# A change to a kernel

A Trainium2 kernel in raw Bass. Each change is traced through the code before it is run; then its result is given, and at the end why.

## The inputs

From the reference program:

~~~python
kernel_name = 'mk_early_fusion_d1_tok_img512_r4_ea23ac'
~~~

The reference program's inputs, by name, type and shape:

~~~text
x: float32 [32, 3, 224, 224]
txt: float32 [32, 77, 128]
L0_tok_w: float32 [128, 768]
L0_tok_b: float32 [128]
L0_attn_w_qkv: float32 [384, 128]
L0_attn_b_qkv: float32 [384]
L0_attn_w_pre: float32 [8, 8]
L0_attn_w_post: float32 [8, 8]
L0_attn_w_out: float32 [128, 128]
L0_attn_b_out: float32 [128]
L0_ffn_Wg: float32 [128, 8]
L0_ffn_W1: float32 [8, 128, 512]
L0_ffn_b1: float32 [8, 512]
L0_ffn_W2: float32 [8, 512, 128]
L0_ffn_b2: float32 [8, 128]
L0_ffn_ln_g: float32 [128]
L0_ffn_ln_b: float32 [128]
L0_ffn_out_g: float32 [128]
L0_ffn_out_b: float32 [128]
~~~

## The kernel

This version passes the check below. Parts that the changes do not touch are left out, as marked.

~~~python
import numpy as np
import concourse.bass as bass
from concourse import mybir
from contextlib import ExitStack
B, C, IMG, P16 = 32, 3, 224, 16
HP = IMG // P16
TXT, D, NH, DH = 77, 128, 8, 16
NE, FH = 8, 512
NPATCH = HP * HP
N = NPATCH + TXT
R = NPATCH // 2
NT = 3
# ... lines 13 to 24 left out
TILES = (2 * B * N + NE * 127) // 128
# ... lines 26 to 29 left out
def early_fusion_kernel(nc, x, txt, w_tok, w_qkvr, b_qkr, b_v, w_pre, w_post, w_out, b_out, w_gate,
# ... lines 31 to 36 left out
    with ctx:
        def sb(name, shape, dt=f32):
            return ctx.enter_context(nc.sbuf_tensor(name, shape, dt))
# ... lines 40 to 47 left out
        wout = sb("wout", [D, D])
        bout = sb("bout", [R, D])
        wgate = sb("wgate", [D, NE])
        w1hi = sb("w1hi", [D, NE * FH], f32r)
        w1lo = sb("w1lo", [D, NE * FH], f32r)
        b1hl = sb("b1hl", [2, NE * FH], f32r)
        w2s = sb("w2s", [128, NE * FC * D])
        b2hl = sb("b2hl", [2, NE * D], f32r)
        lng = sb("lng", [D, 1])
        lnb = sb("lnb", [D, 1])
        outg = sb("outg", [R, D])
        outb = sb("outb", [R, D])
        cosT = sb("cosT", [D, 2, NP])
        idn = sb("idn", [128, 128])
        iot = sb("iot", [R, NE])
        mhalf = sb("mhalf", [R, NT])
        epsT = sb("epsT", [R, NT])
        mone = sb("mone", [R, NT])
        one3 = sb("one3", [R, NT])
        pk = sb("pk", [2, 2])
        one2 = sb("one2", [2, 128])
        ones2 = sb("ones2", [2, 128], f32r)
        cst = sb("cst", [R, 4, NT, NE])
        trf = sb("trf", [R, 2, R])
        trb = sb("trb", [R, 2, R], bf16)
        stage = sb("stage", [128, 2, 2048])
        xt = sb("xt", [KR + 1, HP * IMG])
        H0 = sb("H0", [R, NT, D])
        HB = sb("HB", [R, 2, NT, D])
        bst = sb("bst", [R, NT, 6])
        hold = sb("hold", [R, 1])
        holdp = sb("holdp", [R, 2 + UP])
        mv1 = sb("mv1", [R, NT, 2])
        rs1 = sb("rs1", [R, NT])
        xn = sb("xn", [R, NT, D])
        xnT = sb("xnT", [D, NP])
        xnR = sb("xnR", [D, 128 // RK, RK])
        rc = sb("rc", [D, 2, NP])
        rsn = sb("rsn", [D, 2, NP])
        qT = sb("qT", [D, 2, NP])
        kT = sb("kT", [D, NP])
        khi = sb("khi", [D, 2, NP], f32r)
        klo = sb("klo", [D, 2, NP], f32r)
        QR = 2
        qhi = sb("qhi", [D, QR, NP], f32r)
        qlo = sb("qlo", [D, QR, NP], f32r)
        V = sb("V", [128, FULL + 1, D])
        VP = sb("VP", [128, NH, FULL, D])
        VR = sb("VR", [128, NR, D])
        nmax = sb("nmax", [R, NH * NT])
        esum = sb("esum", [R, NH * NT])
        rsum = sb("rsum", [R, NH * NT])
        E = sb("E", [R, EB, NT, NP])
        ER = sb("ER", [R, NR, NT, 128])
        AT = sb("AT", [128, 2, FULL, NP])
        ATR = sb("ATR", [128, NR, NP])
        oT = sb("oT", [D, NP])
        H1 = sb("H1", [R, NT, D])
        mv2 = sb("mv2", [R, NT, 2])
        nr2 = sb("nr2", [R, 2, NT])
        kept = sb("kept", [R, B, 2, NT])
# ... lines 109 to 114 left out
        gl = sb("gl", [R, NT, NE])
# ... lines 116 to 132 left out
        slf = sb("slf", [R, 2, NT])
# ... lines 134 to 141 left out
        tabf = sb("tabf", [1, 4, TILES])
# ... lines 143 to 172 left out
        names = """tok_weights qkv_weights small_weights w1_loaded w2_loaded b1_loaded setup_gpsimd setup_vector vp_rest
            weights_rounded bias_steps x_loaded txt_loaded kept_h norm_kept rest av_rest tok_ps xnT_ps qk_ps v_ps h0 bn1 bn2 bn3
            stats1 stats2 stats3 rstd1 rstd1_steps xn xnT_sb hb rope qk_sb k_hi k_lo q_hi q_lo vb vp scores_ps
            max exp recip probs probsT_ps probsT_sb av_ps attn_sb proj_ps h1 rstd2 rstd2_steps y2 xhat x2T_ps
            x2T_sb gate_ps gate_sb top8 logit_gap gap_exp conf_steps masks both share_steps routed_cols rank_ps pos_steps pos_read
            slots scat0 scat1 table_steps table_ready tails row0 row1 row2 row3 xT_ps xa x_hi x_lo hidden_ps
            gelu hT_ps hT_sb out_ps out_sb cols place out0 out1 out2 out3 in0 in1 in2 in3 nr3 y3 t3
            rstd3 rstd3_steps carried residual3 c3 fin st0 st1 st2 st3"""
        S = {n: sem(n) for n in names.split()}
# ... lines 182 to 188 left out
        def behind(i, g, lag, has):
            if g < lag:
                return (i - 1, g - lag + NH) if has["res"] else None
# ... lines 192 to 194 left out
        def steps(eng, step):
            def peeled(i):
                step(i, i % 2, dict(attn=i < B, emb=i < B - 1, res=1 <= i <= B, rout=i >= 2, late=i >= 3,
                                     load=i < B - 2))
            every = dict(attn=True, emb=True, res=True, rout=True, late=True, load=True)
# ... lines 200 to 206 left out
        def slots(eng, total, stages, by_expert=()):
# ... lines 208 to 241 left out
        def _(sp):
# ... lines 243 to 252 left out
            def load_txt(b):
                if below(b, 1):
                    sp.wait_ge(S["setup_gpsimd"], 1)
                else:
                    sp.wait_ge(S["xn"], b)
                    sp.wait_ge(S["hb"], b)
# ... lines 259 to 268 left out
            def step(i, par, has):
                if has["load"]:
                    load(i + 2)
                if has["res"]:
# ... lines 273 to 278 left out
            sp.wait_ge(S["table_ready"], 1)
# ... lines 280 to 292 left out
            slots(sp, TILES, [(0, load_tile)])
# ... lines 294 to 305 left out
            def store(k, p):
                sp.wait_ge(S["fin"], k + 1)
                for t in range(NT):
                    n = R if t < 2 else TXT
                    sp.dma_start(out[k, t * R:t * R + n, :], fin[p][0:n, t, :]).then_inc(S[f"st{p}"], 16)
            slots(sp, B, [(3, load_image), (0, store)])
            for u in range(UP):
                sp.wait_ge(S[f"st{u}"], 12 * B)
        @block.gpsimd
        def _(pool):
# ... lines 316 to 319 left out
            g_.memset(mhalf[:], -0.5)
# ... lines 321 to 329 left out
            def norm1(b):
# ... lines 331 to 333 left out
                g_.tensor_tensor(rs1[:], rs1[:], mhalf[:], ALU.pow).then_inc(S["rstd1"], 1)
            def hb(b, par):
                pool.wait_ge(S["h0"], b + 1)
                pool.wait_ge(S["txt_loaded"], 16 * (b + 1))
                if not below(b, 2):
                    pool.wait_ge(S["h1"], b - 1)
                g_.tensor_tensor(HB[:, par], H0[:], bout[:].unsqueeze(1).broadcast_to([R, NT, D]),
                                 ALU.add).then_inc(S["hb"], 1)
            def rope_add(b, par, n):
                pool.wait_ge(S["rope"], 4 * b + 2 * n + 2)
                if n == 0:
                    if not below(b, 2):
                        pool.wait_ge(S["q_lo"], NH * (b - 1))
                    dst = qT[:, par]
                else:
                    if not below(b, 1):
                        pool.wait_ge(S["k_hi"], b)
                        pool.wait_ge(S["k_lo"], b)
                    dst = kT[:]
                g_.tensor_tensor(dst, rc[:, n, :], rsn[:, n, :], ALU.add).then_inc(S["qk_sb"], 1)
# ... lines 354 to 367 left out
                r, at = g * RK // 128, g * RK % 128
                if at == 0 and not below(i, 1):
                    pool.wait_ge(S["probsT_ps"], AC * (i - 1) + (AC // NR) * (r + 1))
                g_.tensor_tensor(ER[:, r, :, at:at + RK], E[:, g % EB, :, FULL * 128:FULL * 128 + RK],
                                 rsum[:, NT * g:NT * g + NT].unsqueeze(2).broadcast_to([R, NT, RK]), ALU.mult
                                 ).then_inc(S["rest"], 1)
            def norm2(b):
                st = S["rstd2_steps"]
                pool.wait_ge(S["stats2"], b + 1)
                g_.tensor_tensor(tv2[:, 0], mv2[:, :, 1], epsT[:], ALU.add).then_inc(st, 1)
                pool.wait_ge(st, 6 * b + 1)
                g_.tensor_tensor(nr2[:, 0], tv2[:, 0], mhalf[:], ALU.pow).then_inc(st, 1)
                pool.wait_ge(st, 6 * b + 2)
                g_.tensor_tensor(nm2[:], mv2[:, :, 0], nr2[:, 0], ALU.mult)
                g_.tensor_tensor(tv2[:, 1], mv2[:, :, 1], nr2[:, 0], ALU.mult).then_inc(st, 1)
                pool.wait_ge(st, 6 * b + 3)
                g_.tensor_tensor(nr2[:, 1], nm2[:], mone[:], ALU.mult).then_inc(S["rstd2"], 1)
                g_.tensor_tensor(tv2[:, 2], tv2[:, 1], nr2[:, 0], ALU.mult).then_inc(st, 1)
                pool.wait_ge(st, 6 * b + 4)
                g_.tensor_tensor(tv2[:, 0], tv2[:, 2], epsT[:], ALU.add).then_inc(st, 1)
                pool.wait_ge(st, 6 * b + 5)
                g_.tensor_tensor(rr2[:], tv2[:, 0], mhalf[:], ALU.pow).then_inc(st, 1)
            def shares(j):
                st = S["share_steps"]
                pool.wait_ge(S["gap_exp"], j + 1)
                g_.tensor_tensor(ed1[:], ed[:], one3[:], ALU.add).then_inc(st, 1)
                pool.wait_ge(st, 5 * j + 1)
# ... lines 395 to 400 stand in the diff
                pool.wait_ge(st, 5 * j + 4)
                g_.tensor_tensor(cm[:].rearrange("p k t e -> p (k t) e"), mk[:].rearrange("p k t e -> p (k t) e"),
                                 cf[:].rearrange("p k t -> p (k t)").unsqueeze(2).broadcast_to([R, 2 * NT, NE]),
                                 ALU.mult)
                g_.tensor_tensor(dd[:], ms[:], tokb[:], ALU.mult).then_inc(st, 1)
            def routed_columns(j, par):
                pool.wait_ge(S["share_steps"], 5 * j + 5)
                pool.wait_ge(S["xhat"], j + 1)
                g_.tensor_tensor(xr[:, par, :, D:D + NE], cm[:, 0], cm[:, 1], ALU.add)
                g_.tensor_tensor(xr[:, par, :, D + NE:ROW], dd[:], mk[:, 1], ALU.add)
                g_.tensor_scalar(tokb[:], tokb[:], 2.0 * N, None, ALU.add).then_inc(S["routed_cols"], 1)
            def scatter(j, par, k):
                if k == 0:
                    pool.wait_ge(S["slots"], j + 1)
                    pool.wait_ge(S["xhat"], j + 1)
                    carry_wait(par)
                for t in range(NT):
                    rows = R if t < 2 else TXT
                    g_.indirect_dma_start(
                        out=routed, out_offset=bass.IndirectOffsetOnAxis(ap=slu[0:rows, par, k, t:t + 1], axis=0),
                        in_=xr[0:rows, par, t, :], in_offset=None).then_inc(S[f"scat{par}"], 16)
            norm1(0)
            hb(0, 0)
            rope_add(0, 0, 0)
            rope_add(0, 0, 1)
            vpost(0, range(4))
            vpost_rest(0, 0)
            def step(i, par, has):
                for g in range(NH):
                    head = behind(i, g, 1, has)
                    if head:
                        rest(*head)
                    if g == 1 and has["late"]:
                        scatter(i - 3, 1 - par, 1)
                    if g == 2:
                        if has["emb"]:
                            norm1(i + 1)
                        if has["attn"]:
                            vpost(i, (4, 5))
                    if g == 3 and has["attn"]:
                        vpost(i, (6, 7))
# ... lines 442 to 461 stand in the diff
            def scatter_out(t, u):
                if not below(t, UP):
                    pool.wait_ge(S["carried"], t - UP + 1)
                pool.wait_ge(S["out_sb"], t + 1)
                pool.wait_ge(S["place"], t + 1)
                carry_wait(2 + u).then_inc(S["carried"], 1)
                g_.indirect_dma_start(
                    out=results.rearrange("n (k d) -> (n k) d", k=2),
                    out_offset=bass.IndirectOffsetOnAxis(ap=du[:, u, :], axis=0), in_=OT[:, u, :], in_offset=None,
                    bounds_check=2 * B * N - 1, oob_is_err=False).then_inc(S[f"out{u}"], 16)
            slots(pool, TILES, [(0, scatter_out)])
            def residual3(k, p):
                pool.wait_ge(S["y3"], k + 1)
                g_.tensor_tensor(H3[p], H3[p], outb[:].unsqueeze(1).broadcast_to([R, NT, D]), ALU.add
                                 ).then_inc(S["residual3"], 1)
            def norm3(k, p):
                pool.wait_ge(S["stats3"], k + 1)
                g_.tensor_tensor(rs3[:, p], mv3[:, p, :, 1], epsT[:], ALU.add).then_inc(S["rstd3_steps"], 1)
                pool.wait_ge(S["rstd3_steps"], k + 1)
                g_.tensor_tensor(rs3[:, p], rs3[:, p], mhalf[:], ALU.pow).then_inc(S["rstd3"], 1)
            slots(pool, B, [(1, residual3), (0, norm3)])
        @block.scalar
        def _(act):
            for a in range(2):
                act.dma_start(stage[:, a, :], w1[:, a * 2048:(a + 1) * 2048]).then_inc(S["w1_loaded"], 16)
            for dst, src in ((w2s, w2), (pk, pick), (tio, tiota), (tailt, tail)):
                act.dma_start(dst[:], src).then_inc(S["w2_loaded"], 16)
# ... lines 489 to 556 left out
                    last = nc.scalar.activation(y2[:, t, :], H1[:, t, :], ACT.Identity, bias=nr2[:, 1, t:t + 1],
                                                scale=nr2[:, 0, t:t + 1])
                last.then_inc(S["y2"], 1)
            def xhat(j, par):
                act.wait_ge(S["y2"], j + 1)
                act.wait_ge(S["rstd2_steps"], 6 * j + 6)
                if not below(j, 2):
                    act.wait_ge(S[f"scat{par}"], 48 * (j - par))
                for t in range(NT):
                    last = nc.scalar.activation(xr[:, par, t, 0:D], y2[:, t, :], ACT.Copy, scale=rr2[:, t:t + 1])
                last.then_inc(S["xhat"], 1)
            normedT(0)
            k_hi(0, 0)
            q_hi(0, 0, 0)
            q_hi(0, 0, 1)
            def step(i, par, has):
                for g in range(NH):
                    if has["attn"]:
                        probs(i, g)
                    head = behind(i, g, 2, has)
                    if head:
                        probsT(*head)
                        if head[1] % 4 == 3:
                            restT(head[0], head[1] // 4)
                    if g == 2 and has["res"]:
                        attn_out(i - 1)
                    if g < NH - 2 and has["attn"]:
# ... lines 584 to 590 stand in the diff
                        x2_T(i - 2)
                    if g == 3 and has["emb"]:
                        normedT(i + 1)
                    if g == 5 and has["res"]:
                        normed2(i - 1)
                    if g == 6 and has["emb"]:
                        k_hi(i + 1, 1 - par)
                    if g == 7 and has["res"]:
                        xhat(i - 1, 1 - par)
            steps(act, step)
            def affine(t, u):
                act.wait_ge(S["xT_ps"], t + 1)
                if not below(t, 2):
                    act.wait_ge(S["x_lo"], t - 1)
                nc.scalar.activation(xa[:, u % 2], PS[:, u % 2, 0:D], ACT.Identity, bias=lnb[:, 0:1],
                                     scale=lng[:, 0:1]).then_inc(S["xa"], 1)
            def gelu(t, u):
                act.wait_ge(S["hidden_ps"], t + 1)
                if not below(t, 2):
                    act.wait_ge(S["hT_ps"], t - 1)
                nc.scalar.activation(hs[:, u % 2], PS[:, 2 + u % 2, :], ACT.Gelu_apprx_tanh).then_inc(S["gelu"], 1)
            def result(t, u):
                act.wait_ge(S["out_ps"], t + 1)
                act.wait_ge(S["cols"], t + 1)
                if not below(t, UP):
                    act.wait_ge(S[f"out{u}"], 4 * (t - u))
                nc.scalar.activation(OT[:, u], PS[:, 6 + u % 2, 0:D], ACT.Copy, scale=cd[:, u, 0:1]
                                     ).then_inc(S["out_sb"], 1)
            slots(act, TILES, [(2, affine), (1, gelu), (-1, result)])
# ... lines 620 to 628 left out
            slots(act, B, [(0, normed3)])
        @block.vector
        def _(dve):
# ... lines 632 to 637 left out
            dve.wait_ge(S["setup_vector"], 2)
            v.tensor_copy(ones2[:], one2[:]).then_inc(S["setup_vector"], 1)
            dve.wait_ge(S["setup_vector"], 3)
            for a in range(2):
                v.tensor_tensor(w1lo[:, a * 2048:(a + 1) * 2048], stage[:, a, :],
                                w1hi[:, a * 2048:(a + 1) * 2048].bitcast(f32),
                                ALU.subtract).then_inc(S["weights_rounded"], 1)
            dve.wait_ge(S["w2_loaded"], 64)
            tmp = VP[0:2].rearrange("p h t d -> p (h t d)")
            bs = S["bias_steps"]
            for n, (dst, src, loaded) in enumerate(((b1hl[:, 0:2048], stage[0:2, 0], 32),
                                                    (b1hl[:, 2048:4096], stage[0:2, 1], 32),
                                                    (b2hl[:], stage[0:2, 0, 0:NE * D], 48))):
                cols = dst.shape[1]
                dve.wait_ge(S["b1_loaded"], loaded)
                v.tensor_copy(dst, src).then_inc(bs, 1)
                dve.wait_ge(bs, 4 * n + 1)
                v.tensor_tensor(tmp[:, 0:cols], src, dst.bitcast(f32), ALU.subtract).then_inc(bs, 1)
                dve.wait_ge(bs, 4 * n + 2)
                v.tensor_scalar(src, dst.bitcast(f32), pk[:, 0:1], None, ALU.mult).then_inc(bs, 1)
                dve.wait_ge(bs, 4 * n + 3)
                v.scalar_tensor_tensor(dst, tmp[:, 0:cols], pk[:, 1:2], src, ALU.mult, ALU.add).then_inc(bs, 1)
            dve.wait_ge(S["small_weights"], 16 * NSMALL)
            v.tensor_copy(trb[:], trf[:])
            v.tensor_copy(base[:], cst[:, 2, 0, :]).then_inc(S["setup_vector"], 1)
            def stats(src, mv, b, bn, done):
                for t in range(NT):
                    last = v.bn_stats(bst[:, t, :], src[:, t, :])
                last.then_inc(bn, 1)
                dve.wait_ge(bn, b + 1)
                v.tensor_copy(hold[:], bst[:, 0, 0:1])
# ... lines 669 to 675 stand in the diff
                else:
                    dve.wait_ge(S["hb"], b)
                v.tensor_copy(H0[:, 0:2, :], PS[0:R, MA, 0:2 * D].rearrange("p (t d) -> p t d", t=2)
                              ).then_inc(S["h0"], 1)
                dve.wait_ge(S["txt_loaded"], 16 * (b + 1))
                dve.wait_ge(S["h0"], b + 1)
                stats(H0, mv1, b, S["bn1"], S["stats1"])
            def normed(b):
                dve.wait_ge(S["rstd1"], b + 1)
                if not below(b, 1):
                    dve.wait_ge(S["xnT_ps"], b)
                for t in range(NT):
                    last = v.tensor_scalar(xn[:, t, :], H0[:, t, :], mv1[:, t, 0:1], rs1[:, t:t + 1],
                                           ALU.subtract, ALU.mult)
                last.then_inc(S["xn"], 1)
            def rope_mul(b, n):
                for m, (dst, bank) in enumerate(((rc, MA), (rsn, MB))):
                    dve.wait_ge(S["qk_ps"], 4 * b + 2 * n + m + 1)
                    if m == 0 and not below(b, 1):
                        dve.wait_ge(S["qk_sb"], 2 * b - 1 + n)
                    v.scalar_tensor_tensor(dst[:, n, :], PS[:, bank, 0:NP], bqk[:, 2 * n + m:2 * n + m + 1],
                                           cosT[:, m, :], ALU.add, ALU.mult).then_inc(S["rope"], 1)
            def values(b):
                dve.wait_ge(S["v_ps"], b + 1)
                if not below(b, 1):
                    dve.wait_ge(S["vp"], NH * b)
                    dve.wait_ge(S["vp_rest"], NR * b)
                v.tensor_tensor(V[:], PS[:, MA, 0:(FULL + 1) * D].rearrange("p (t d) -> p t d", d=D),
                                bv[:].unsqueeze(1).broadcast_to([128, FULL + 1, D]), ALU.add).then_inc(S["vb"], 1)
            def q_lo(i, par, g):
                dve.wait_ge(S["q_hi"], NH * i + g + 1)
                dve.wait_ge(S["qk_sb"], 2 * i + 1)
                v.scalar_tensor_tensor(qlo[:, g % QR, :], qT[:, par, :], wpre[:, g:g + 1],
                                       qhi[:, g % QR, :].bitcast(f32), ALU.mult, ALU.subtract).then_inc(S["q_lo"], 1)
            def k_lo(b, par):
                dve.wait_ge(S["k_hi"], b + 1)
                v.tensor_tensor(klo[:, par], kT[:], khi[:, par].bitcast(f32), ALU.subtract).then_inc(S["k_lo"], 1)
            def head_probs(i, g):
                dve.wait_ge(S["exp"], NT * (NH * i + g + 1))
                v.reciprocal(rsum[:, NT * g:NT * g + NT], esum[:, NT * g:NT * g + NT]).then_inc(S["recip"], 1)
                dve.wait_ge(S["recip"], NH * i + g + 1)
                for t in range(NT):
                    last = v.tensor_scalar(E[:, g % EB, t, 0:FULL * 128], E[:, g % EB, t, 0:FULL * 128],
                                           rsum[:, NT * g + t:NT * g + t + 1], None, ALU.mult)
                last.then_inc(S["probs"], 1)
            def head_max(i, g):
                for t in range(NT):
                    n = NT * g + t
                    dve.wait_ge(S["scores_ps"], NH * NT * i + n + 1)
                    v.tensor_reduce(nmax[:, n:n + 1], PS[0:R, t, 0:N], AX.X, ALU.max, negate=True
                                    ).then_inc(S["max"], 1)
            def residual(j, par):
                dve.wait_ge(S["proj_ps"], j + 1)
                dve.wait_ge(S["hb"], j + 1)
                if not below(j, 1):
                    dve.wait_ge(S["y2"], j)
                    dve.wait_ge(S["kept_h"], 16 * j)
                v.tensor_tensor(H1[:], PS[0:R, MB, 0:NT * D].rearrange("p (t d) -> p t d", t=NT), HB[:, par],
                                ALU.add).then_inc(S["h1"], 1)
                dve.wait_ge(S["h1"], j + 1)
                stats(H1, mv2, j, S["bn2"], S["stats2"])
            def keep(j):
# ... lines 738 to 747 stand in the diff
                    last = v.max(m8[:, t, :], gl[:, t, :])
                last.then_inc(S["top8"], 1)
                dve.wait_ge(S["top8"], j + 1)
                v.tensor_tensor(dl[:], m8[:, :, 1], m8[:, :, 0], ALU.subtract).then_inc(S["logit_gap"], 1)
                for t in range(NT):
                    last = v.max_index(ix8[:, t, :], m8[:, t, :], gl[:, t, :])
                last.then_inc(S["conf_steps"], 1)
            def experts(j):
                cs = S["conf_steps"]
                dve.wait_ge(cs, 3 * j + 1)
                v.tensor_copy(ixf[:].rearrange("p k t -> p t k"), ix8[:, :, 0:2]).then_inc(cs, 1)
                dve.wait_ge(cs, 3 * j + 2)
                v.tensor_tensor(eq[:].rearrange("p k t e -> p (k t) e"),
                                iot[:].unsqueeze(1).broadcast_to([R, 2 * NT, NE]),
                                ixf[:].rearrange("p k t -> p (k t)").unsqueeze(2).broadcast_to([R, 2 * NT, NE]),
                                ALU.is_equal).then_inc(cs, 1)
                dve.wait_ge(cs, 3 * j + 3)
                v.tensor_tensor(mk[:], eq[:], cst[:, 0:2], ALU.mult).then_inc(S["masks"], 1)
            def places(j, par):
                st = S["pos_steps"]
                dve.wait_ge(S["rank_ps"], j + 1)
                dve.wait_ge(S["routed_cols"], j + 1)
                v.tensor_tensor(ps_[:], PS[0:R, MB, 0:NT * NE].rearrange("p (t e) -> p t e", t=NT),
                                base[:].unsqueeze(1).broadcast_to([R, NT, NE]), ALU.add).then_inc(st, 1)
                dve.wait_ge(st, 3 * j + 1)
                for k in range(2):
                    v.tensor_tensor(sl[:, k], mk[:, k], ps_[:], ALU.mult)
                v.tensor_tensor(base[:], PS[0:R, MB, NT * NE:(NT + 1) * NE], base[:], ALU.add
                                ).then_inc(S["pos_read"], 1)
                dve.wait_ge(S["pos_read"], j + 1)
                v.tensor_reduce(slf[:], sl[:], AX.X, ALU.add).then_inc(st, 1)
                dve.wait_ge(st, 3 * j + 2)
# ... lines 780 to 786 stand in the diff
            values(0)
            k_lo(0, 0)
            q_lo(0, 0, 0)
            def step(i, par, has):
                for g in range(NH):
                    if has["attn"]:
# ... lines 793 to 823 stand in the diff
            done = [0]
            def then(ins):
                done[0] += 1
                ins.then_inc(ts, 1)
                dve.wait_ge(ts, done[0])
            region = cst[0:1, 2, 0, :]
            then(v.tensor_copy(basu[:], base[0:1, :]))
            then(v.tensor_tensor(cnt[:], base[0:1, :], region, ALU.subtract))
            then(v.tensor_scalar(cni[:, 0], cnt[:], 127.0, None, ALU.add))
            then(v.tensor_scalar(cni[:, 1], cni[:, 0], 7, None, ALU.logical_shift_right))
            then(v.tensor_copy(ntl[:], cni[:, 1]))
            then(v.tensor_copy(cum[:, 0:1], ntl[:, 0:1]))
            for e in range(1, NE):
                then(v.tensor_tensor(cum[:, e:e + 1], cum[:, e - 1:e], ntl[:, e:e + 1], ALU.add))
            then(v.tensor_tensor(adr[:, 0], cum[:], ntl[:], ALU.subtract))
            then(v.tensor_scalar(adr[:, 1], adr[:, 0], -128.0, None, ALU.mult))
            then(v.tensor_tensor(adr[:, 2], adr[:, 1], region, ALU.add))
            then(v.tensor_tensor(adr[:, 0, 0:NE - 1], adr[:, 2, 1:NE], adr[:, 2, 0:NE - 1], ALU.subtract))
            L = NE - 1
            then(v.tensor_tensor(cmp_[:], tio[:, 0].unsqueeze(2).broadcast_to([1, TILES, NE]),
                                 cum[:].unsqueeze(1).broadcast_to([1, TILES, NE]), ALU.is_ge))
            then(v.tensor_tensor(cda[:, :, 0:L], cmp_[:, :, 0:L],
                                 adr[:, 0, 0:L].unsqueeze(1).broadcast_to([1, TILES, L]), ALU.mult))
            then(v.tensor_reduce(tabf[:, 0], cmp_[:, :, 0:L], AX.X, ALU.add))
            then(v.tensor_reduce(tabf[:, 1], cda[:, :, 0:L], AX.X, ALU.add))
            then(v.tensor_tensor(tabf[:, 1], tabf[:, 1], tio[:, 1], ALU.add))
            then(v.tensor_scalar(tabf[:, 2], tabf[:, 1], -1.0, float(DUMMY), ALU.mult, ALU.add))
            then(v.tensor_tensor(tabf[:, 3], tabf[:, 2], cmp_[:, :, L], ALU.mult))
            then(v.tensor_tensor(tabf[:, 1], tabf[:, 1], tabf[:, 3], ALU.add))
            then(v.tensor_copy(tab[:, 0], tabf[:, 0]))
            then(v.tensor_copy(tab[:, 1], tabf[:, 1]))
            v.tensor_copy(hold[0:1], tabf[:, 0, 0:1]).then_inc(S["table_ready"], 1)
            def columns(t, u, e):
                dve.wait_ge(S[f"row{u}"], 4 * (t - u) + 16)
                if not below(t, UP):
                    dve.wait_ge(S[f"out{u}"], 4 * (t - u))
                v.tensor_copy(hold[:], mhalf[:, 0:1])
                v.tensor_copy(cd[:, u, :].unsqueeze(2),
                              XB[:, u, D:ROW].rearrange("p (k e) -> p k e", k=2)[:, :, bass.ds(e, 1)]
                              ).then_inc(S["cols"], 1)
                dve.wait_ge(S["cols"], t + 1)
                v.tensor_copy(du[:, u, :], cd[:, u, 1:2]).then_inc(S["place"], 1)
            def split(t, u):
                dve.wait_ge(S["xa"], t + 1)
                if not below(t, 2):
                    dve.wait_ge(S["hidden_ps"], t - 1)
                v.tensor_copy(xhi[:, u % 2], xa[:, u % 2]).then_inc(S["x_hi"], 1)
                dve.wait_ge(S["x_hi"], t + 1)
                v.tensor_tensor(xlo[:, u % 2], xa[:, u % 2], xhi[:, u % 2].bitcast(f32), ALU.subtract
                                ).then_inc(S["x_lo"], 1)
            def hiddenT(t, u):
                dve.wait_ge(S["hT_ps"], t + 1)
                if not below(t, 2):
                    dve.wait_ge(S["out_ps"], t - 1)
                v.tensor_copy(GT[:, u % 2], PS[:, 4 + u % 2, :]).then_inc(S["hT_sb"], 1)
            slots(dve, TILES, [(2, split), (1, columns), (0, hiddenT)], (columns,))
            def stats_back(k, p):
                if not below(k, UP):
                    dve.wait_ge(S["y3"], k - UP + 1)
                v.tensor_copy(nr3[:, p], kept[:, bass.ds(k, 1)].rearrange("p a n t -> p (a n) t")
                              ).then_inc(S["nr3"], 1)
            def sum3(k, p):
                dve.wait_ge(S[f"in{p}"], 16 * (k - p) + 64)
                v.tensor_tensor(T3[p], RES[p][:, :, 0, :], RES[p][:, :, 1, :], ALU.add).then_inc(S["t3"], 1)
                dve.wait_ge(S["y3"], k + 1)
                dve.wait_ge(S["t3"], 2 * k + 1)
                v.tensor_tensor(T3[p], T3[p], Y3[p], ALU.add).then_inc(S["t3"], 1)
                dve.wait_ge(S["t3"], 2 * k + 2)
                stats(T3[p], mv3[:, p], k, S["bn3"], S["stats3"])
            def output(k, p):
# ... lines 894 to 900 left out
                if not below(k, UP):
                    dve.wait_ge(S[f"st{p}"], 12 * (k - p))
# ... lines 903 to 906 left out
            slots(dve, B, [(3, stats_back), (0, sum3), (-1, output)])
        @block.tensor
        def _(pe):
# ... lines 910 to 948 left out
            def scores(i, par, g):
                pe.wait_ge(S["q_lo"], NH * i + g + 1)
                if g == 0:
                    pe.wait_ge(S["k_lo"], i + 1)
# ... lines 953 to 986 left out
            def proj(j):
                pe.wait_ge(S["attn_sb"], j + 1)
                if not below(j, 1):
                    pe.wait_ge(S["gate_sb"], j)
                for t in range(NT):
                    last = mm(PS[0:R, MB, t * D:(t + 1) * D], oT[:, t * R:(t + 1) * R], wout[:], start=True, stop=True)
                last.then_inc(S["proj_ps"], 1)
# ... lines 994 to 1008 left out
            def rank(j, emb):
                pe.wait_ge(S["both"], j + 1)
                if emb:
                    pe.wait_ge(S["rope"], 4 * (j + 4))
                elif below(j, B - 1):
                    pe.wait_ge(S["h1"], j + 2)
                m_, z = msb[:].rearrange("p t e -> p (t e)"), NT * NE
                before, every = trb[:, 0, :], trb[:, 1, :]
                mm(PS[0:R, MB, 0:z], before, m_, start=True, stop=False)
                mm(PS[0:R, MB, NE:z], every, m_[:, 0:2 * NE], start=False, stop=False)
                mm(PS[0:R, MB, 2 * NE:z], every, m_[:, 0:NE], start=False, stop=False)
                for t in range(NT):
                    last = mm(PS[0:R, MB, z:z + NE], every, m_[:, t * NE:(t + 1) * NE], start=False,
                              stop=(t == NT - 1))
                last.then_inc(S["rank_ps"], 1)
            tok(0, 0)
            tok(0, 1)
            pe.wait_ge(S["small_weights"], 16 * NSMALL)
            xn_T(0)
            pe.wait_ge(S["qkv_weights"], 48)
            for n in range(2):
                for m in range(2):
                    qk(0, n, m)
            vproj(0)
            def step(i, par, has):
                emb = has["emb"]
                for g in range(NH):
                    if has["attn"]:
                        scores(i, par, g)
                    if emb:
                        if g < 2:
# ... lines 1040 to 1049 stand in the diff
                    last = behind(i, g, 3, has)
                    if last:
                        weighted(*last)
# ... lines 1053 to 1060 stand in the diff
                        weighted_rest(last[0], last[1] // 4)
                    if g == 0 and has["rout"]:
                        x2T_(i - 2, par)
                    if g == 1 and has["rout"]:
                        gate(i - 2)
            steps(pe, step)
            pe.wait_ge(S["table_ready"], 1)
            pe.wait_ge(S["attn_sb"], B)
            pe.wait_ge(S["bias_steps"], 12)
            def rowsT(t, u):
                pe.wait_ge(S[f"row{u}"], 4 * (t - u) + 16)
                if not below(t, 2):
                    pe.wait_ge(S["xa"], t - 1)
                tr(PS[:, u % 2, 0:D], XB[:, u, 0:D], idn[:]).then_inc(S["xT_ps"], 1)
            def hidden(t, u, e):
                pe.wait_ge(S["x_lo"], t + 1)
                if not below(t, 2):
                    pe.wait_ge(S["gelu"], t - 1)
                cols, o = bass.ds(e * FH, FH), PS[:, 2 + u % 2, :]
                mm(o, xhi[:, u % 2], w1hi[:, cols], start=True, stop=False)
                mm(o, xlo[:, u % 2], w1hi[:, cols], start=False, stop=False)
                mm(o, xhi[:, u % 2], w1lo[:, cols], start=False, stop=False)
                mm(o, ones2[:], b1hl[:, cols], start=False, stop=True).then_inc(S["hidden_ps"], 1)
            def hT(t, u):
                pe.wait_ge(S["gelu"], t + 1)
                if not below(t, 2):
# ... lines 1087 to 1099 left out
            slots(pe, TILES, [(2, rowsT), (1, hidden), (0, hT), (-1, second)], (hidden, second))
# ... lines 1101 to 1166 left out
~~~

## The check

Each version is built for the chip and then run in the instruction-level simulator with its race detector on. The run must end, and the outputs must be finite and agree with the reference within bounds. A version can fail by a data race, a semaphore race, a deadlock, NaN or inf, wrong values, a read of memory that it has not written, or a refusal by the build. The simulator fills memory that was never written with NaN and refuses most reads of bytes that still belong to an earlier tile.

## Change 1, to the kernel above

~~~diff
--- before.py
+++ after.py
@@ -395,6 +395,8 @@
                 g_.tensor_tensor(cf[:, 0, :], ed1[:], mone[:], ALU.pow).then_inc(st, 1)
                 pool.wait_ge(st, 5 * j + 2)
                 g_.tensor_tensor(cf[:, 1, :], ed[:], cf[:, 0, :], ALU.mult).then_inc(st, 1)
+            def both_masks(j):
+                st = S["share_steps"]
                 pool.wait_ge(S["masks"], j + 1)
                 g_.tensor_tensor(msb[:], mk[:, 0], mk[:, 1], ALU.add).then_inc(S["both"], 1)
                 g_.tensor_tensor(ms[:], mk[:, 0], mk[:, 1], ALU.add).then_inc(st, 1)
@@ -442,20 +444,23 @@
                         vpost_rest(i, 1)
                     if g == 0 and has["late"]:
                         scatter(i - 3, 1 - par, 0)
-                    if g == 4 and has["rout"]:
-                        shares(i - 2)
                     if g == 4 and has["res"]:
                         norm2(i - 1)
-                    if g == 5 and has["emb"]:
-                        rope_add(i + 1, 1 - par, 0)
-                    if g == 6 and has["emb"]:
-                        rope_add(i + 1, 1 - par, 1)
-                        hb(i + 1, 1 - par)
-                    if g == 6 and has["rout"]:
-                        routed_columns(i - 2, par)
+                    if g == 5:
+                        if has["emb"]:
+                            rope_add(i + 1, 1 - par, 0)
+                        if has["rout"]:
+                            shares(i - 2)
+                    if g == 6:
+                        if has["emb"]:
+                            rope_add(i + 1, 1 - par, 1)
+                        if has["rout"]:
+                            both_masks(i - 2)
+                            routed_columns(i - 2, par)
                     if g == 7 and has["emb"]:
                         vpost(i + 1, range(4))
                         vpost_rest(i + 1, 0)
+                        hb(i + 1, 1 - par)
             steps(pool, step)
             scatter(B - 1, 1, 0)
             scatter(B - 1, 1, 1)
@@ -584,7 +589,7 @@
                         q_hi(i, par, g + 2)
                     if g >= NH - 2 and has["emb"]:
                         q_hi(i + 1, 1 - par, g + 2 - NH)
-                    if g == 3 and has["rout"]:
+                    if g == 4 and has["rout"]:
                         act.wait_ge(S["logit_gap"], i - 1)
                         nc.scalar.activation(ed[:], dl[:], ACT.Exp).then_inc(S["gap_exp"], 1)
                     if g == 0 and has["rout"]:
@@ -669,7 +674,7 @@
                 for t in range(NT):
                     last = v.bn_aggr(mv[:, t, :], bst[:, t, :])
                 last.then_inc(done, 1)
-            def tokens(b):
+            def token_stats(b):
                 dve.wait_ge(S["tok_ps"], b + 1)
                 if below(b, 1):
                     dve.wait_ge(S["setup_gpsimd"], 4)
@@ -738,10 +743,11 @@
                 dve.wait_ge(S["rstd2"], j + 1)
                 v.tensor_copy(kept[:, bass.ds(j, 1)].rearrange("p a n t -> p (a n) t"), nr2[:]
                               ).then_inc(S["norm_kept"], 1)
-            def top(j):
+            def logits(j):
                 dve.wait_ge(S["gate_ps"], j + 1)
                 v.tensor_copy(gl[:], PS[0:R, MB, 0:NT * NE].rearrange("p (t e) -> p t e", t=NT)
                               ).then_inc(S["gate_sb"], 1)
+            def top(j):
                 dve.wait_ge(S["gate_sb"], j + 1)
                 v.tensor_copy(hold[:], gl[:, 0, 0:1])
                 for t in range(NT):
@@ -780,7 +786,7 @@
                 v.tensor_copy(slu[:, par], slf[:]).then_inc(st, 1)
                 dve.wait_ge(st, 3 * j + 3)
                 v.tensor_copy(hold[:], slf[:, 0, 0:1]).then_inc(S["slots"], 1)
-            tokens(0)
+            token_stats(0)
             normed(0)
             rope_mul(0, 0)
             rope_mul(0, 1)
@@ -793,31 +799,33 @@
                         head_max(i, g)
                         if g < NH - 1:
                             q_lo(i, par, g + 1)
+                    if g == 7 and has["emb"]:
+                        k_lo(i + 1, 1 - par)
+                        q_lo(i + 1, 1 - par, 0)
                     head = behind(i, g, 1, has)
                     if head:
                         head_probs(*head)
-                    if g == 0 and has["rout"]:
-                        keep(i - 2)
-                    if g == 1 and has["emb"]:
-                        tokens(i + 1)
-                    if g == 2:
-                        if has["emb"]:
+                    if has["emb"]:
+                        if g == 1:
+                            token_stats(i + 1)
+                        if g == 2:
                             normed(i + 1)
-                        if has["rout"]:
-                            top(i - 2)
+                        if g in (4, 5):
+                            rope_mul(i + 1, g - 4)
+                        if g == 6:
+                            values(i + 1)
                     if g == 3 and has["res"]:
                         residual(i - 1, 1 - par)
-                    if g in (4, 5) and has["emb"]:
-                        rope_mul(i + 1, g - 4)
-                    if g == 6 and has["emb"]:
-                        values(i + 1)
-                    if g == 3 and has["rout"]:
-                        experts(i - 2)
-                    if g == 7:
-                        if has["emb"]:
-                            k_lo(i + 1, 1 - par)
-                            q_lo(i + 1, 1 - par, 0)
-                        if has["rout"]:
+                    if has["rout"]:
+                        if g == 0:
+                            keep(i - 2)
+                        if g == 2:
+                            logits(i - 2)
+                        if g == 4:
+                            top(i - 2)
+                        if g == 6:
+                            experts(i - 2)
+                        if g == 7:
                             places(i - 2, par)
             steps(dve, step)
             ts = S["table_steps"]
@@ -1040,10 +1048,6 @@
                             tok(i + 1, g)
                         if g == 6:
                             vproj(i + 1)
-                    if g == 7 and has["rout"]:
-                        rank(i - 2, emb)
-                    if g == 3 and has["res"]:
-                        proj(i - 1)
                     head = behind(i, g, 2, has)
                     if head:
                         probs_T(*head)
@@ -1053,8 +1057,12 @@
                     if g in (4, 5) and emb:
                         qk(i + 1, g - 4, 0)
                         qk(i + 1, g - 4, 1)
+                    if g == 3 and has["res"]:
+                        proj(i - 1)
                     if g == 3 and emb:
                         xn_T(i + 1)
+                    if g == 7 and has["rout"]:
+                        rank(i - 2, emb)
                     if head and head[1] % 4 == 3:
                         rest_T(head[0], head[1] // 4)
                     if last and last[1] % 4 == 3:
~~~

### Trace

1. Hunks, in order.
 - Pool `shares` is cut in two. `both_masks(j)` takes the `masks` wait, `msb`, `ms`, `cm` and `dd`, on `share_steps` and `both`.
 - Pool `step`: `norm2` stays at g 4, `shares` goes to g 5, and `both_masks` with `routed_columns` runs at g 6. `hb(i + 1)` goes from g 6 to the end of g 7 (`HB`, `H0`).
 - Scalar: the Exp of `dl` into `ed` goes from g 3 to g 4 (`logit_gap`, `gap_exp`).
 - Vector: `tokens` is renamed `token_stats`, and `top` is cut into `logits` (PSUM bank MB into `gl`) and `top`.
 - Vector `step`: `logits` at g 2, `top` at g 4, `experts` at g 6, `places` still at g 7. `k_lo` and `q_lo` of i+1 now precede `head_probs` at g 7.
 - Tensor `step`: `proj` (g 3) and `rank` (g 7), both in MB, come after `probs_T` and `weighted`.

2. Names and counts. Both printed calls of `tokens` are renamed. `both_masks` defines its own `st`. `share_steps` per j: `ed1` 1, `cf[:, 0]` 2, `cf[:, 1]` 3, `ms` 4, `dd` 5. The waits are 5j+1 and 5j+2 in `shares`, 5j+4 before `cm`, and 5j+5 in `routed_columns`. For j=0 these are 1, 2, 4, 5; for j=31 they are 156, 157, 159, 160. All increments are Pool's, in unchanged order, so the cut leaves the counts alone. No operand or shape changes.

3. Does the cut expose a buffer to its earlier reader? At i=5, j=3, `shares(3)` rewrites `ed1` and `cf` before waiting on `masks`. It has waited `gap_exp` 4, from an Exp that waited `logit_gap` 4. The Vector instruction behind that follows `places(2)`, which waited `routed_cols` 3, which follows `share_steps` 15. The old reads of `cf`, `ed` and `ed1` are behind that chain. `dl` is also covered: `top(3)` writes it after `places(2)`, and `share_steps` implies the Exp of j=2. `both_masks(3)` writes `msb`, `cm` and `dd` after `masks` 4, and `experts(3)` is behind the same `places(2)`, which waited both `rank_ps` 3 and `routed_cols` 3. `tokb`'s previous write carries `routed_cols`. Closed.

4. `norm2(i - 1)` now runs before `shares(i - 2)`. The old order gave Pool a `gap_exp` wait before `norm2` wrote `rr2`, and `rr2` is read by Scalar's `xhat(i - 2)`, issued at g 7 of step i-1. Is that write still held back? `norm2` waits `stats2` i. Vector's `residual(i - 1)` waits `proj_ps` i, whose `proj` waits `pe.wait_ge(S["attn_sb"], j + 1)`. Scalar produces `attn_sb` by `attn_out(i - 1)` at g 2 of step i, after `xhat(i - 2)`. The Trainium skill's PSUM page gives ScalarE a strict FIFO queue; the body of `attn_out` is left out, but its call is Scalar's. This also covers i=32, where no `probs` are issued. `nr2` is covered too: `keep(i - 2)` precedes `residual` on Vector, and `residual` waits `y2`. Closed by `stats2`.

5. `hb` at the end of g 7. Take i=5: `hb(6)` needs `h0` 7 (Vector g 1), `txt_loaded` 112, and `h1` 5 from `residual(4)` at g 3 of the same step. The reader of that `HB` half, `residual(4)`, is therefore finished. Before it on Pool, `vpost(6, range(4))` wants the values issued on Vector at g 6; its body is left out. The later users are `token_stats(7)`, waiting `hb` 7 at step 6 g 1, `load_txt(7)`, waiting `hb` 7, and `residual(6)`, waiting `hb` 7 at step 7 g 3. Could SP stall a cycle? SP's step 5 runs `load(7)` and its `res` part first, and then blocks in `load_txt(7)` until Pool's step 5 g 7. `kept_h` 16·5 is wanted by `residual(5)` at step 6 g 3, later than that Pool point. Text for `hb(6)` comes from `load_txt(6)`, in SP's step 4, which waits on `hb(5)`. No cycle. At i=0, `hb(1)` skips the `h1` wait; the last is `hb(31)` at i=30.

6. `logits` and `top` on Vector, with bank MB. `gate(i - 2)` runs at Tensor g 1, `logits` reads at g 2, and `proj(i - 1)` waits `gate_sb` i-1, which is `logits(i - 2)`'s increment. That bank handover remains. `gl` is rewritten by `logits(j)` after `experts(j - 1)` waited `conf_steps` 3(j-1)+1, the last reader `max_index`. `top` keeps `dve.wait_ge(S["gate_sb"], j + 1)` before reading. `experts(j)` waits 3j+1, 3j+2 and 3j+3, with increments from `top`, then `ixf`, then `eq`. `places` reads `mk` after `routed_cols` j+1, which Pool gives after waiting `masks`. Ordered.

7. Exp at g 4: does a wait cross itself? Scalar waits `logit_gap` after `probs(i, 4)`, `probsT(i, 2)` and `q_hi(i, 6)`. Vector reaches `top` at g 4 after `head_max(i, 4)`, `q_lo(i, 5)`, `head_probs(i, 3)` and `rope_mul(i + 1, 0)`. `q_hi(i, 5)` is Scalar g 3; `qk(i + 1, 0, ·)` is Tensor g 4 and comes after `normedT` at Scalar g 3. `head_probs(i, 3)` needs exps from Scalar g 3. Nothing there needs a Scalar instruction behind the wait. Pool's `shares` at g 5 wants `gap_exp` from g 4. Closed.

8. `k_lo` and `q_lo` ahead of `head_probs(i, 6)` at g 7. `k_hi(i + 1)` and `q_hi(i + 1, 0)` are Scalar g 6. The former takes kT from Pool's `rope_add(i + 1, 1)` at g 6, behind `rest(i, 5)` (Vector `head_probs(i, 5)`, g 6) and `shares` (step 7). `rope_add` wants `rope` 4(i+1)+4, given at Vector g 5. Scalar g 6 also has `probsT(i, 4)`, wanting probabilities from Vector g 5. None needs `head_probs(i, 6)`. The `qlo` slot 0 reader, `scores(i, 6)`, is finished since `head_max(i, 6)` waited its `scores_ps`. `klo[:, 1 - par]` was last read by step i-1's scores, waited likewise. Bodies of `k_hi` and `q_hi` are left out, but their call order is printed.

9. Tensor order. `proj` at g 3 follows `probs_T(i, 1)` and `weighted(i, 0)`, and still precedes `xn_T` at g 3 and `qk` at g 4. The probabilities for head 1 come from Vector g 2, before `residual` blocks at g 3. `attn_out(i - 1)` at Scalar g 2 needs `weighted(i - 1, 7)`, Tensor g 2. No loop.
`rank` at g 7 follows `probs_T(i, 5)` and `weighted(i, 4)`, fed by Vector g 6 and Scalar g 6. It waits `both` from Pool g 6, after `experts` at Vector g 6. Vector blocks in `places` at g 7 only after `head_probs(i, 6)`, while `rank` wants heads up to 5. `routed_columns` needs `xhat(i - 2)` from step i-1. With `emb`, `rope` 4(i+2) covers the MB reads by `rope_mul`, since 4(i+1)+4 is that number. At i=31 and 32 it waits `h1` j+2; at i=33 `both` follows `logits(31)`. Tensor and Vector therefore stay apart in MB, as the PSUM page requires for one bank and quadrant.

10. Tail: step 33 runs `logits`, `top`, `experts`, `places` for j=31, `shares(31)` and `both_masks(31)`. `scatter(B - 1, 1, ·)` follows. The table code starts after `places(31)`. Complete.

11. Weighing: no fault was found in the printed lines. The riskiest new access is `norm2` writing `rr2` without the preceding `gap_exp` wait. It is closed by the chain `attn_sb`, `proj_ps`, `stats2`. The remaining doubt lies in waits inside left-out bodies. The forecast is that the version passes.

Verdict before the run: it passes the check (chance of passing: 88 in 100).

### Result

The version failed with a data race.

~~~text
RaceCondition: Single-core race (core 0)
WRITE(hold) without proper synchronization with prior op WRITE(hold) which is DVE instruction #3468, but this WRITE is only synchronized with DVE instructions through #3467.
Prior Instruction I-5948 : DVE TensorCopy wait:S[bn2]>=32 out=[dt.float32@hold_set:[[1, 98], [1, 1]]] in=[dt.float32@bst_set:[[18, 98], [1, 1]]] 
Current Instruction I-5953 : DVE TensorCopy wait:S[gate_sb]>=31 out=[dt.float32@hold_set:[[1, 98], [1, 1]]] in=[dt.float32@gl_set:[[24, 98], [1, 1]]] 
~~~

## Trying a fix

Both writes of `hold` are Vector's. The prior one waited `bn2` 32: `stats` inside `residual(31)`, step 32, g 3. The current one waited `gate_sb` 31: `top(30)`, step 32, g 4. Before the cut, the `gate_sb` increment came after that copy of `hold`; now `logits(30)` gives it at g 2, ahead of `residual(31)`, so it proves nothing about #3468. The moved call `top(i - 2)` under `if g == 4` sets this off. In steps up to 31, `head_probs(i, 3)` waits its own `recip` between the two; step 32 has no such head. A possible repair is a wait on a Vector increment after the copy: `stats2`, at the end of `residual`. In `top` it would be `stats2` j+2, which never arrives for j=31.

~~~diff
--- before.py
+++ after.py
@@ -740,4 +740,5 @@
                 dve.wait_ge(S["h1"], j + 1)
                 stats(H1, mv2, j, S["bn2"], S["stats2"])
+                dve.wait_ge(S["stats2"], j + 1)
             def keep(j):
                 dve.wait_ge(S["rstd2"], j + 1)
~~~

`stats(H1, ...)` adds one to `stats2` on the last `bn_aggr`, after the copy into `hold`, so the new wait for j+1 covers #3468 before `top(30)`. The increment stands ahead of the wait on the same engine, so no cycle or count change arises. Other printed writes of `hold` follow a `bn`, `stats2`, `gate_sb` or `pos_steps` wait that covers the preceding one. The remaining risk is a second race in the drained steps 32 and 33, hidden so far. Chance of passing: 88 in 100.

The patched version passed the check.

The run confirms that the wait orders the two writes of `hold`; the patched version was not run on a chip. The wait adds more order than needed: it stands in every `residual` and also covers `bn_aggr`. By the printed code, a guarded wait for `stats2` 32 before `top(30)` in step 32 would do; that was not run. The forecast's "Other printed writes" is too wide: the table's copy follows `table_steps`, and `columns` a row wait. The try's sentence that the `gate_sb` increment came after "that copy of `hold`" before the cut is also wrong. In the passing kernel `top(30)` ran at g 2 of step 32, ahead of `residual(31)` at g 3, and the increment covered only the earlier copies. The change both moved the `hold` copy of `top` behind the one in `residual(31)` and left the increment ahead of it.

## Why change 1 failed

The rule comes from the message: program order on Vector does not order two writes; a wait or an explicit drain must cover the first. In the passing kernel `top` raised `gate_sb` from its own copy immediately before waiting, which covered every earlier Vector instruction.

No printed line reads `hold`, so as far as the printed code shows either write order leaves the results alone. Not run on a chip.

The trace in hindsight. Step 6 went wrong. It quoted `dve.wait_ge(S["gate_sb"], j + 1)`, checked `gl`, `conf_steps` and `mk`, and closed with "Ordered." The next line, `v.tensor_copy(hold[:], gl[:, 0, 0:1])`, was never examined as a write, and step 1 did not list `hold` among the buffers touched.

The step assumed that a kept wait keeps its whole protection. Listing the writers of `hold` shows `stats` with no increment on its copy; Vector did not wait on the later `done` increment before `top`, and that is the wait the patched version adds.

Step 10 ran only step 33 as the tail. The flags `attn=i < B` and `res=1 <= i <= B` single out step 32, where `residual` still runs at g 3 but the head work at g 4 is gone.

Step 11 named `rr2` as the riskiest access; the newly exposed one was this scratch write.

To carry over. When a function is split so that a same-engine increment moves away from its wait, list every access to a shared buffer issued between the two, scratch writes included, and run the drain steps where the other work that carried a wait drops out.
